# A change to a kernel

A Trainium2 kernel in Tile for eight cores. Each change is traced through the code before it is run; then its result is given, and at the end why.

## The inputs

From the reference program:

~~~python
kernel_name = 'mk_seq_postln_d1_jaxref_r4_0efc3c'
_drawn_inputs = setup_float32
def setup_float32(seed: int=0):
    np.random.seed(seed)
    _w = jnp.asarray
    def _L0_attn_setup():
        import jax, jax.numpy as jnp
        import numpy as np
        key = jax.random.key(0)
        ks = jax.random.split(key, 6)
        B, T, D, N = (8, 1024, 256, 16)
        s = 0.02
        return {'x': jax.random.normal(ks[0], (B, T, D), jnp.float32), 'Wd': jax.random.normal(ks[1], (D, D), jnp.float32) * s, 'bd': jnp.zeros((D,), jnp.float32), 'Wb': jax.random.normal(ks[2], (D, N), jnp.float32) * s, 'bb': jnp.zeros((N,), jnp.float32), 'Wc': jax.random.normal(ks[3], (D, N), jnp.float32) * s, 'bc': jnp.zeros((N,), jnp.float32), 'Wo': jax.random.normal(ks[4], (D, D), jnp.float32) * s, 'bo': jnp.zeros((D,), jnp.float32), 'A': jax.random.normal(ks[5], (D, N), jnp.float32) * 0.01}
    _L0_attn_in = _L0_attn_setup()
    def _L0_ffn_setup():
        import jax, jax.numpy as jnp
        import numpy as np
        B, S, H, I, E = (2, 1024, 256, 128, 8)
        key = jax.random.key(0)
        ks = jax.random.split(key, 5)
        scale_h = 1.0 / np.sqrt(H)
        scale_i = 1.0 / np.sqrt(I)
        return {'hidden_states': jax.random.normal(ks[0], (B, S, H), dtype=jnp.float32), 'gate_w': jax.random.normal(ks[1], (E, H), dtype=jnp.float32) * scale_h, 'w_gate': jax.random.normal(ks[2], (E, I, H), dtype=jnp.float32) * scale_h, 'w_up': jax.random.normal(ks[3], (E, I, H), dtype=jnp.float32) * scale_h, 'w_down': jax.random.normal(ks[4], (E, H, I), dtype=jnp.float32) * scale_i}
    _L0_ffn_in = _L0_ffn_setup()
    _d = {'L0_attn_x': _L0_attn_in['x'], 'L0_attn_Wd': _L0_attn_in['Wd'], 'L0_attn_bd': _L0_attn_in['bd'], 'L0_attn_Wb': _L0_attn_in['Wb'], 'L0_attn_bb': _L0_attn_in['bb'], 'L0_attn_Wc': _L0_attn_in['Wc'], 'L0_attn_bc': _L0_attn_in['bc'], 'L0_attn_Wo': _L0_attn_in['Wo'], 'L0_attn_bo': _L0_attn_in['bo'], 'L0_attn_A': _L0_attn_in['A'], 'L0_ffn_gate_w': _L0_ffn_in['gate_w'], 'L0_ffn_w_gate': _L0_ffn_in['w_gate'], 'L0_ffn_w_up': _L0_ffn_in['w_up'], 'L0_ffn_w_down': _L0_ffn_in['w_down']}
    _x0 = _d['L0_attn_x']
    _d['L0_attn_x'] = jax.random.normal(jax.random.fold_in(jax.random.key(0), 1), (4, 1024, 256), dtype=_x0.dtype)
    del _x0
    return _d
def setup_float32(seed=0):
    import zlib
    import numpy as np
    out = dict(_drawn_inputs(seed))
    spreads = {'L0_attn_bd': (0.0, 0.1),
     'L0_attn_bb': (0.0, 0.1),
     'L0_attn_bc': (0.0, 0.1),
     'L0_attn_bo': (0.0, 0.1)}
    factors = {}
    for name, (base, spread) in spreads.items():
        noise = np.random.default_rng([zlib.crc32(name.encode()), seed]).standard_normal(out[name].shape)
        drawn = base * np.exp(spread * noise) if base else spread * noise
        out[name] = jnp.asarray(drawn.astype(out[name].dtype))
    for name, factor in factors.items():
        out[name] = (out[name] * factor).astype(out[name].dtype)
    return out
def setup_inputs():
    return {k: jnp.asarray(v).astype(jnp.bfloat16) for k, v in setup_float32(0).items()}
~~~

## The kernel

This version passes the check below.

~~~python
import math
from concourse import bass, mybir
from concourse.masks import make_identity
from concourse.libnrt import logical_to_physical_core_id, get_dma_mask_from_physical, PhysicalAddress
BF = mybir.dt.bfloat16
F32 = mybir.dt.float32
U32 = mybir.dt.uint32
ACT = mybir.ActivationFunctionType
OP = mybir.AluOpType
AX = mybir.AxisListType
ET = mybir.EngineType
T = 512
D = 256
N = 16
E = 8
I = 128
EPS = 1e-5
BIG = 1e30
L = 80
def input_shard_spec():
    return {"L0_attn_x": (("core_a", "core_b"), None, None)}
def kernel(tc, ins, outs):
    nc = tc.nc
    out = outs[0]
    x = ins["L0_attn_x"]
    Wd, bd = ins["L0_attn_Wd"], ins["L0_attn_bd"]
    Wb, bb = ins["L0_attn_Wb"], ins["L0_attn_bb"]
    Wc, bc = ins["L0_attn_Wc"], ins["L0_attn_bc"]
    Wo, bo, A = ins["L0_attn_Wo"], ins["L0_attn_bo"], ins["L0_attn_A"]
    gw = ins["L0_ffn_gate_w"]
    w_gate, w_up, w_down = ins["L0_ffn_w_gate"], ins["L0_ffn_w_up"], ins["L0_ffn_w_down"]
    def mm(o, l, r, start=True, stop=True):
        nc.tensor.matmul(o, l, r, start=start, stop=stop)
    V, S, G = nc.vector, nc.scalar, nc.gpsimd
    row = lambda h: h[:].rearrange("(a d) -> a d", a=1)
    col = lambda h: h[:].rearrange("(k p) -> p k", p=128)
    kp = lambda h: h[:, :].rearrange("(k p) d -> p k d", p=128)
    with tc.sbuf_pool(name="sb", bufs=1) as sb, tc.psum_pool(name="ps", bufs=1) as ps, tc.tile_pool(name="dr", bufs=1, space=bass.MemoryType.DRAM) as dr:
        def st(shape, dt, name):
            return sb.tile(shape, dt, name=name)
        bank = [ps.tile([128, 512], F32, name=f"bank{i}") for i in range(8)]
        xT = st([128, 2, 2 * T], BF, "xT")
        WoT = st([128, 2, D], BF, "WoT")
        x_tok = st([128, 4, D], BF, "x_tok")
        wgT = st([128, 2, E * I], BF, "wgT")
        wuT = st([128, 2, E * I], BF, "wuT")
        wdT = st([128, E * D], BF, "wdT")
        Wd_sb = st([128, 2, D], BF, "Wd_sb")
        Wo_sb = st([128, 2, D], BF, "Wo_sb")
        AW = st([128, 2, 3, 128], BF, "AW")
        gw_sb = st([E, D], BF, "gw_sb")
        bdb = st([128, 2], BF, "bdb")
        bbb = st([L, 1], BF, "bbb")
        boT = st([128, 2], BF, "boT")
        boB = st([128, D], BF, "boB")
        bcB = st([128, N], BF, "bcB")
        Wsm = st([128, 2, 32], BF, "Wsm")
        with tc.manual_schedule(engines={ET.PE, ET.DVE, ET.Activation, ET.Pool, ET.SP}):
            warm = st([128, 256], F32, "warm")
            V.memset(warm[:], 0.0)
            V.memset(bbb[:], 0.0)
            V.memset(AW[:].rearrange("p a b c -> p (a b c)").bitcast(F32), 0.0)
            H = T // 2
            nc.sync.dma_start_transpose(out=xT[:, :, 0:T], in_=x[0][0:T])
            nc.scalar.dma_start(out=Wd_sb[:], in_=kp(Wd))
            nc.sync.dma_start_transpose(out=xT[:, :, T:2 * T], in_=x[0][T:2 * T])
            nc.scalar.dma_start(out=bdb[:], in_=col(bd))
            nc.scalar.dma_start(out=Wo_sb[:], in_=kp(Wo))
            nc.sync.dma_start(out=bbb[0:N, :], in_=bb[:].rearrange("(p a) -> p a", a=1))
            nc.sync.dma_start(out=bbb[32:48, :], in_=bb[:].rearrange("(p a) -> p a", a=1))
            nc.scalar.dma_start(out=boT[:], in_=col(bo))
            pid = nc.sync.partition_id()
            nc.sync.dma_start(out=x_tok[:], in_=x[0][bass.ds((pid % 2) * T, T)].rearrange("(c p) d -> p c d", p=128))
            nc.sync.dma_start_transpose(out=wgT[:], in_=w_gate[:, :, :].rearrange("e i h -> (e i) h"))
            nc.sync.dma_start_transpose(out=wuT[:], in_=w_up[:, :, :].rearrange("e i h -> (e i) h"))
            nc.sync.dma_start_transpose(out=wdT[:].rearrange("p (o r) -> p o r", o=1), in_=w_down[:, :, :].rearrange("e h i -> (e h) i"))
            nc.gpsimd.dma_start(out=gw_sb[:], in_=gw[:, :])
            nc.gpsimd.dma_start(out=AW[:, :, 1, 0:N], in_=kp(Wb))
            nc.gpsimd.dma_start(out=AW[:, :, 0, 0:N], in_=kp(A))
            identF = st([128, 128], F32, "identF")
            make_identity(nc, identF[:])
            nc.gpsimd.dma_start(out=boB[:], in_=row(bo).to_broadcast([128, D]))
            nc.gpsimd.dma_start(out=Wsm[:, :, 0:N], in_=kp(Wc))
            nc.gpsimd.dma_start(out=bcB[:], in_=row(bc).to_broadcast([128, N]))
            rcv = [st([128, 8, n, D], BF, f"recv{i}") for i, n in enumerate((1, 1, 1, 1))]
            tiny = st([128, 1], F32, "tiny")
            V.memset(tiny[:], 0.0)
            tiny2 = st([128, 2], F32, "tiny2")
            S.activation(tiny2[:, 0:1], tiny[:], ACT.Softplus)
            negD = st([128, 2, 128], BF, "negD")
            V.memset(negD[:].rearrange("p a b -> p (a b)").bitcast(F32), 0.0)
            onep = st([128, 128], BF, "onep")
            V.memset(onep[:], 1.0 / 128)
            one = st([128, H], BF, "one")
            V.memset(one[:], 1.0)
            V.memset(negD[:, 0, 0:N], -1.0 / D)
            V.memset(negD[:, 1, 32:48], -1.0 / D)
            V.memset(negD[:, 1, 64:L], -1.0 / D)
            mhalf = st([128, 4], F32, "mhalf")
            V.memset(mhalf[:], -0.5)
            epsT = st([128, 1], F32, "epsT")
            V.memset(epsT[:], EPS)
            mone = st([48, 1], F32, "mone")
            V.memset(mone[:], -1.0)
            econ = st([48, 1], F32, "econ")
            V.memset(econ[:], math.e)
            warmb = warm[:].bitcast(BF)
            def dummy(n, b):
                for _ in range(n):
                    mm(bank[b][:, :], warmb[:, 0:128], warmb[:, :])
            dummy(6, 7)
            aq = [bank[0][:, 0:H], bank[3][:, 0:H]]
            for q in range(2):
                mm(aq[q], onep[:, :], one[:, :], True, False)
            flagsrc = st([48, 4], F32, "flagsrc")
            V.memset(flagsrc[:], 0.0)
            V.memset(flagsrc[0:N, 0:1], 1.0)
            V.memset(flagsrc[0:N, 3:4], 1.0)
            V.memset(flagsrc[32:48, 1:2], 1.0)
            iota8 = st([128, E], F32, "iota8")
            for e in range(E):
                V.memset(iota8[:, e:e + 1], float(e))
            init = st([L, 1], F32, "init")
            V.memset(init[:], 0.0)
            V.memset(init[64:L, :], 1.0)
            I48 = st([48, N], F32, "I48")
            V.memset(I48[:], 0.0)
            IfP = st([128, 2 * N], F32, "IfP")
            V.memset(IfP[:], 0.0)
            Ifs, IPP = IfP[:, 0:N], IfP[:, N:2 * N]
            vp = nc.vector.partition_id()
            fl = st([48, 2], F32, "fl")
            V.tensor_copy(fl[:, 0:1], flagsrc[:, bass.ds(vp % 2, 1)])
            V.tensor_copy(fl[:, 1:2], flagsrc[:, bass.ds(vp % 2 + 2, 1)])
            vown = (vp % 2) * T
            oh = st([128, 128], BF, "oh")
            V.memset(oh[:], 0.0)
            X = st([128, T], F32, "X")
            V.memset(X[:], 0.0)
            sm = bank[1]
            pb = sm[:, 192:256]
            bdT = st([128, 2], F32, "bdT")
            bbT = st([L, 1], F32, "bbT")
            gsum = st([E, 1], F32, "gsum")
            gmean = st([E, 1], F32, "gmean")
            gwc = st([E, D], F32, "gwc")
            ident = st([128, 128], BF, "ident")
            identB = st([128, 128], BF, "identB")
            IPX = st([128, N], F32, "IPX")
            V.tensor_copy(bdT[:], bdb[:])
            V.memset(IPX[:], 0.0)
            V.tensor_copy(ident[:], identF[:])
            V.tensor_reduce(gsum[:], gw_sb[:], AX.X, OP.add)
            V.tensor_copy(AW[:, :, 2, 32:48], AW[:, :, 1, 0:N])
            V.tensor_scalar(gmean[:], gsum[:], 1.0 / D, None, op0=OP.mult)
            V.tensor_copy(I48[0:N, :], identF[0:N, 0:N])
            V.tensor_copy(I48[32:48, :], identF[32:48, 32:48])
            V.tensor_copy(AW[:, :, 0, 32:48], AW[:, :, 0, 0:N])
            V.tensor_scalar(gwc[:], gw_sb[:], gmean[:], None, op0=OP.subtract)
            sp = [st([128, 2, T], BF, "sp0"), st([128, 2, T], BF, "sp1")]
            nB = st([L, T], F32, "nB")
            b1 = st([L, T], F32, "b1")
            def delta(dst, k, toks):
                for j in range(2):
                    mm(dst, Wd_sb[:, j, k * 128:(k + 1) * 128], xT[:, j, toks], j == 0, j == 1)
            def soft(src, h, k, sl):
                S.activation(sp[h][:, k, sl], src, ACT.Softplus, bias=bdT[:, k:k + 1], scale=1.0)
            qs = [slice(0, H), slice(H, T)]
            ownT = st([128, 2, T], BF, "ownT")
            Wlo = st([128, 2, 16], BF, "Wlo")
            pS = st([128, 24], F32, "pS")
            pgS = st([128, 16], F32, "pgS")
            bog = pS[:, 16:24]
            ghi = Wsm[:, :, 16:24]
            pg = pgS[:].rearrange("p (k e) -> p k e", k=2)
            pw = pS[:, 0:16].rearrange("p (k e) -> p k e", k=2)
            sA = st([48, 1], F32, "sA")
            fsA = st([48, 2], F32, "fsA")
            nmA = st([48, 1], F32, "nmA")
            eA = st([48, 1], F32, "eA")
            eA1 = st([48, 1], F32, "eA1")
            V.tensor_scalar(bbT[:], bbb[:], -1.0, None, op0=OP.mult)
            V.tensor_copy(IPP[64:L, :], identF[64:L, 64:L])
            pcs = [(0, 0, 0), (0, 1, 0), (0, 0, 1), (1, 0, 0), (1, 1, 0), (0, 1, 1), (1, 0, 1), (1, 1, 1)]
            def piece(i):
                h, k, q = pcs[i]
                d = bank[4 + i % 4][:, 0:H]
                delta(d, k, slice(h * T + q * H, h * T + q * H + H))
                soft(d, h, k, qs[q])
            for i in range(5):
                piece(i)
            for k in range(2):
                mm(pb[:, 40:41], AW[:, k, 0, :], negD[:, 0, 0:1], k == 0, k == 1)
            V.tensor_copy(nmA[:], pb[0:48, 40:41])
            V.tensor_copy(ownT[:], xT[:, :, bass.ds(vown, T)])
            xb = st([128, 4, D], F32, "xb")
            def ch_xb(c):
                G.tensor_tensor(xb[:, c, :], x_tok[:, c, :], boB[:], op=OP.add)
            bq = [bank[2][:, 0:H], bank[4][:, 0:H]]
            def bmm(i):
                for h in range(2):
                    for j in range(2):
                        mm(bq[i], AW[:, j, 1 + h, :], xT[:, j, slice(h * T + i * H, h * T + i * H + H)], h == 0 and j == 0, h == 1 and j == 1)
            def amm(i):
                for h in range(2):
                    for k in range(2):
                        mm(aq[i], negD[:, h, :], sp[h][:, k, qs[i]], False, h == 1 and k == 1)
            def b_(i):
                V.scalar_tensor_tensor(b1[:, qs[i]], aq[i][0:L, :], -1.0, nB[:, qs[i]], op0=OP.add, op1=OP.mult)
            def scan(i):
                V.tensor_tensor_scan(X[0:L, qs[i]], aq[i][0:L, :], b1[:, qs[i]], init[:] if i == 0 else X[0:L, H - 1:H], OP.mult, OP.add)
            bmm(0)
            V.tensor_scalar(nB[:, qs[0]], bq[0][0:L, :], -1.0, bbT[:], op0=OP.mult, op1=OP.add)
            V.tensor_scalar(identB[:], identF[:], -BIG, None, op0=OP.mult)
            G.tensor_tensor(eA[:], econ[:], nmA[:], op=OP.pow)
            G.tensor_scalar(eA1[:], eA[:], 1.0, None, op0=OP.add)
            G.tensor_tensor(sA[:], eA1[:], mone[:], op=OP.pow)
            G.tensor_scalar(fsA[:], fl[:], sA[:], None, op0=OP.mult)
            ch_xb(0)
            piece(5)
            piece(6)
            amm(0)
            b_(0)
            scan(0)
            piece(7)
            bmm(1)
            S.activation(nB[:, qs[1]], bq[1][0:L, :], ACT.Identity, bias=bbT[:], scale=-1.0)
            amm(1)
            b_(1)
            scan(1)
            for k in range(2):
                nc.tensor.transpose(pb[:, k * 8:8 + k * 8], gwc[:, k * 128:(k + 1) * 128], identF[0:E, 0:E])
            S.activation(pgS[:], pb[:, 0:16], ACT.Identity)
            G.tensor_copy(ghi, pg)
            G.tensor_tensor(Wlo[:, :, 0:8], pg, ghi, op=OP.subtract)
            for o in range(2):
                for k in range(2):
                    mm(bank[6][:, o * 256 + k * 128:o * 256 + k * 128 + 128], Wo_sb[:, k, o * 128:(o + 1) * 128], ident[:])
            S.activation(Ifs[0:48, :], I48[:], ACT.Identity, scale=fsA[:, 0:1])
            S.activation(IPX[0:N, :], I48[0:N, :], ACT.Identity, scale=fsA[0:N, 1:2])
            S.activation(WoT[:], bank[6][:, :].rearrange("p (o d) -> p o d", o=2), ACT.Identity)
            zv = lambda c: (bank[4][:, 0:256], bank[5][:, 0:256], bank[3][:, 0:256], bank[3][:, 256:512])[c]
            def zmm(c):
                for j in range(2):
                    mm(zv(c), ownT[:, j, c * 128:(c + 1) * 128], Wo_sb[:, j, :], j == 0, j == 1)
            CG = st([128, 4, 2 * N], F32, "CG")
            lx = st([128, 4, E], F32, "lx")
            smc = bank[2][:, 256:320].rearrange("p (c f) -> p c f", c=4)
            smg = bank[2][:, 320:384].rearrange("p (c f) -> p c f", c=4)
            def bcast(ap, n):
                return ap.unsqueeze(1).to_broadcast([128, 4, n])
            for c in range(4):
                for j in range(2):
                    mm(smc[:, c, :], ownT[:, j, c * 128:(c + 1) * 128], Wsm[:, j, 0:N], j == 0, j == 1)
            ch_xb(1); ch_xb(2)
            HP = [bank[7][:, 0:2 * N], bank[6][:, 0:2 * N], sm[:, 64:96], sm[:, 96:128]]
            P0 = bank[5][:, 0:N]
            s = st([128, 4], F32, "s")
            v = st([128, 4, D], BF, "v")
            mv = st([128, 4, 2], F32, "mv")
            rh = st([128, 4], F32, "rh")
            xsT = st([128, 4, 2, 128], BF, "xsT")
            mine = st([128, 4, D], BF, "mine")
            lg = st([128, 4, E], F32, "lg")
            mx = st([128, 4, 8], F32, "mx")
            ix = st([128, 4, 8], U32, "ix")
            ixf = st([128, 4], F32, "ixf")
            ohT = st([3 * E, 128], BF, "ohT")
            ohD = dr.tile([3 * E, 128], BF, name="ohD")
            msk = [st([128, 512], BF, f"msk{q}") for q in range(3, 7)]
            nmr2 = st([128, 4], F32, "nmr2")
            dh = st([128, 128], BF, "dh")
            dr = st([128, 128], BF, "dr")
            nb = st([128, 4, E], BF, "nb")
            th = st([128, 4], F32, "th")
            r = st([128, 4], F32, "r")
            nmr = st([128, 4], F32, "nmr")
            xs = st([128, 4, D], BF, "xs")
            bn = st([128, 4, 6], F32, "bn")
            vr = st([128, 4], F32, "vr")
            jk = st([128, 2 * N], F32, "jk")
            zs = st([128, 4, D], F32, "zs")
            def ch_hps(c):
                l = X[:, c * 128:(c + 1) * 128]
                if c == 0:
                    mm(HP[0][:, 0:N], l, Ifs)
                    mm(P0, l, IPP)
                else:
                    mm(HP[c], l, IfP[:, :])
            def ch_carry():
                mm(HP[0][:, N:2 * N], X[:, T - 1:T].to_broadcast([128, 128]), IPX[:, :])
            def ch_s(c):
                V.tensor_tensor_reduce(jk[:], HP[c], CG[:, c, :], 1.0, 0.0, OP.mult, OP.add, s[:, c:c + 1])
            def ch_v_dve(c):
                V.scalar_tensor_tensor(v[:, c, :], zv(c), s[:, c:c + 1], xb[:, c, :], op0=OP.mult, op1=OP.add)
            def ch_zs(c):
                S.activation(zs[:, c, :], zv(c), ACT.Identity, scale=s[:, c:c + 1])
            def ch_vadd(c):
                G.tensor_tensor(v[:, c, :], zs[:, c, :], xb[:, c, :], op=OP.add)
            def ch_stat(c):
                V.bn_stats(bn[:, c, :], v[:, c, :])
                V.bn_aggr(mv[:, c, :], bn[:, c, :])
                V.tensor_scalar(vr[:, c:c + 1], mv[:, c, 1:2], 4.0, 4.0 * EPS, op0=OP.mult, op1=OP.add)
            def ch_ix(c, n=1):
                for q in range(c, c + n):
                    V.max_index(ix[:, q, :], mx[:, q, :], lg[:, q, :])
                V.tensor_copy(ixf[:, c:c + n], ix[:, c:c + n, 0])
                V.tensor_tensor(nb[:, c:c + n, :], iota8[:].unsqueeze(1).to_broadcast([128, n, E]), ixf[:, c:c + n].unsqueeze(2).to_broadcast([128, n, E]), op=OP.not_equal)
            def ch_pow(c0, n):
                G.tensor_tensor(rh[:, c0:c0 + n], vr[:, c0:c0 + n], mhalf[:, 0:n], op=OP.pow)
            def ch_tanh(c):
                S.activation(th[:, c:c + 1], mx[:, c, 0:1], ACT.Tanh, scale=rh[:, c:c + 1])
            def ch_r(c, n=1):
                V.scalar_tensor_tensor(r[:, c:c + n], th[:, c:c + n], 1.0, rh[:, c:c + n], op0=OP.add, op1=OP.mult)
            def ch_nmr(c, n):
                V.scalar_tensor_tensor(nmr[:, c:c + n], mv[:, c:c + n, 0], -1.0, r[:, c:c + n], op0=OP.mult, op1=OP.mult)
            def ch_xs(c):
                V.tensor_scalar(xs[:, c, :], v[:, c, :], mv[:, c, 0:1], r[:, c:c + 1], op0=OP.subtract, op1=OP.mult)
            def ch_xs_act(c):
                S.activation(xs[:, c, :], v[:, c, :], ACT.Identity, bias=nmr[:, c:c + 1], scale=r[:, c:c + 1])
            def ch_T(c):
                for k in range(2):
                    mm(sm[:, 256 + k * 128:384 + k * 128], xs[:, c, k * 128:(k + 1) * 128], ident[:] if c else dr[:])
            def ch_Tc(c):
                S.activation(xsT[:, c, :, :], sm[:, 256:512].rearrange("p (k t) -> p k t", k=2), ACT.Identity)
            gu_banks = [(bank[5], bank[6]), (bank[4], bank[7])]
            acc_bank = [bank[0], bank[3], bank[0], bank[3]]
            hs = {}
            def gu_g(k, mid=None):
                c, g = k // 2, k % 2
                ub, gb = gu_banks[(k + 1) % 2]
                for e in range(4):
                    ee = 4 * g + e
                    if e == 2 and mid:
                        mid()
                    oo = gb[:, e * 128:(e + 1) * 128]
                    for j in range(2):
                        mm(oo, wgT[:, j, ee * 128:(ee + 1) * 128], xsT[:, c, j, :], j == 0, 3 <= k < 7 and j == 1)
                    if k < 3 or k == 7:
                        mm(oo, nb[:, c, ee:ee + 1].to_broadcast([128, 128]), identB[:], False, True)
                sg = st([128, 512], BF, f"sg{k}")
                S.activation(sg[:], gb[:, :], ACT.Silu)
                hs[k] = (st([128, 512], BF, f"h{k}"), sg, ub)
            def ubv(k, e):
                ub = gu_banks[(k + 1) % 2][0]
                return bank[2][:, e * 128 - 256:e * 128 - 128] if k == 7 and e >= 2 else ub[:, e * 128:(e + 1) * 128]
            def gu_u(k):
                c, g = k // 2, k % 2
                for e in range(4):
                    ee = 4 * g + e
                    for j in range(2):
                        mm(ubv(k, e), wuT[:, j, ee * 128:(ee + 1) * 128], xsT[:, c, j, :], j == 0, j == 1)
            def smul(k):
                sg = hs[k][1]
                V.tensor_tensor(sg[:], sg[:], msk[k - 3][:], op=OP.mult)
            def hmul(k):
                h, sg, ub = hs[k]
                if k < 7:
                    V.tensor_tensor(h[:], ub[:, :], sg[:], op=OP.mult)
                else:
                    V.tensor_tensor(h[:, 0:256], ub[:, 0:256], sg[:, 0:256], op=OP.mult)
                    V.tensor_tensor(h[:, 256:512], bank[2][:, 0:256], sg[:, 256:512], op=OP.mult)
            def down(k):
                c, g = k // 2, k % 2
                for e in range(4):
                    ee = 4 * g + e
                    if ee == 0:
                        mm(acc_bank[c][:, 0:256], dg[:, c, :], v[:, c, :], True, False)
                    mm(acc_bank[c][:, 0:256], hs[k][0][:, e * 128:(e + 1) * 128], wdT[:, ee * 256:(ee + 1) * 256], False, ee == 7)
            dg = st([128, 4, 128], BF, "dg")
            bnf = st([128, 4, 6], F32, "bnf")
            m2 = st([128, 4, 2], F32, "m2")
            vrf = st([128, 4], F32, "vrf")
            r2 = st([128, 4], F32, "r2")
            def diag(c):
                G.tensor_scalar(dg[:, c, :], ident[:], rh[:, c:c + 1], 2.0, op0=OP.mult, op1=OP.mult)
            def ln_s(c):
                V.bn_stats(bnf[:, c, :], acc_bank[c][:, 0:256])
                V.bn_aggr(m2[:, c, :], bnf[:, c, :])
            def ln_c(c):
                V.bn_aggr(m2[:, c, :], bnf[:, c, :])
                V.tensor_scalar(vrf[:, c:c + 1], m2[:, c, 1:2], EPS, None, op0=OP.add)
                G.tensor_tensor(r2[:, c:c + 1], vrf[:, c:c + 1], mhalf[:, 0:1], op=OP.pow)
            def ln_a(c):
                ln_s(c)
                V.tensor_scalar(vrf[:, c:c + 1], m2[:, c, 1:2], EPS, None, op0=OP.add)
                G.tensor_tensor(r2[:, c:c + 1], vrf[:, c:c + 1], mhalf[:, 0:1], op=OP.pow)
            def ln_b_act(c):
                G.tensor_scalar(nmr2[:, c:c + 1], m2[:, c, 0:1], r2[:, c:c + 1], -1.0, op0=OP.mult, op1=OP.mult)
                S.activation(mine[:, c, :], acc_bank[c][:, 0:256], ACT.Identity, bias=nmr2[:, c:c + 1], scale=r2[:, c:c + 1])
            def ln_b(c):
                V.tensor_scalar(mine[:, c, :], acc_bank[c][:, 0:256], m2[:, c, 0:1], r2[:, c:c + 1], op0=OP.subtract, op1=OP.mult)
            def ln_last(c):
                ln_s(c)
                S.activation(vrf[:, c:c + 1], m2[:, c, 1:2], ACT.Sqrt, bias=epsT[:])
                V.reciprocal(r2[:, c:c + 1], vrf[:, c:c + 1])
                ln_b(c)
            V.tensor_tensor(CG[:, :, 0:N], smc, bcast(bcB[:], N), op=OP.add)
            dummy(1, 0)
            ch_hps(0)
            V.tensor_tensor(CG[:, 0, N:2 * N], P0, CG[:, 0, 0:N], op=OP.mult)
            zmm(0)
            ch_carry()
            for d in range(2):
                n = 0
                for o in range(2):
                    for rr in (Wsm[:, o, 16:24], Wlo[:, o, 0:8]):
                        mm(pb[:, 16 + d * 8:24 + d * 8], WoT[:, o, d * 128:(d + 1) * 128], rr, n == 0, n == 3)
                        n += 1
            n = 0
            for k in range(2):
                for rr in (Wsm[:, k, 16:24], Wlo[:, k, 0:8]):
                    mm(pb[:, 32:40], boT[:, k:k + 1].to_broadcast([128, 128]), rr, n == 0, n == 3)
                    n += 1
            S.activation(pS[:], pb[:, 16:40], ACT.Identity)
            S.activation(tiny2[:, 1:2], tiny[:], ACT.Silu)
            G.tensor_copy(Wsm[:, :, 24:32], pw)
            G.tensor_tensor(Wlo[:, :, 8:16], pw, Wsm[:, :, 24:32], op=OP.subtract)
            ch_xb(3)
            ch_s(0); ch_v_dve(0); ch_stat(0); ch_pow(0, 1)
            zmm(1); zmm(2)
            dummy(1, 0)
            ch_hps(1)
            for c in range(4):
                for j in range(2):
                    l = ownT[:, j, c * 128:(c + 1) * 128]
                    mm(smg[:, c, :], l, Wsm[:, j, 16:32], j == 0, False)
                    mm(smg[:, c, :], l, Wlo[:, j, :], False, j == 1)
            ch_hps(2); ch_hps(3)
            V.tensor_tensor(CG[:, 1:4, N:2 * N], CG[:, 1:4, 0:N], HP[0][:, N:2 * N].unsqueeze(1).to_broadcast([128, 3, N]), op=OP.mult)
            V.tensor_tensor(lx[:], smg[:, :, 0:8], bcast(bog, E), op=OP.add)
            ch_s(1); ch_zs(1); ch_vadd(1)
            V.scalar_tensor_tensor(lg[:, 0, :], smg[:, 0, 8:16], s[:, 0:1], lx[:, 0, :], op0=OP.mult, op1=OP.add)
            V.max(mx[:, 0, :], lg[:, 0, :])
            ch_tanh(0)
            V.tensor_scalar(xs[:, 0, :], v[:, 0, :], mv[:, 0, 0:1], None, op0=OP.subtract)
            V.tensor_scalar(dh[:], ident[:], rh[:, 0:1], None, op0=OP.mult)
            V.max_index(ix[:, 0, :], mx[:, 0, :], lg[:, 0, :])
            dummy(2, 0)
            zmm(3)
            ch_s(2)
            V.scalar_tensor_tensor(dr[:], dh[:], th[:, 0:1], dh[:], op0=OP.mult, op1=OP.add)
            ch_s(3)
            ch_zs(2); ch_zs(3); ch_vadd(2)
            ch_T(0); ch_Tc(0)
            V.bn_stats(bn[:, 1, :], v[:, 1, :])
            V.tensor_copy(ixf[:, 0:1], ix[:, 0:1, 0])
            V.tensor_tensor(lg[:, 1:4, :], smg[:, 1:4, 8:16], s[:, 1:4].unsqueeze(2).to_broadcast([128, 3, E]), op=OP.mult)
            V.tensor_tensor(nb[:, 0, :], iota8[:], ixf[:, 0:1].to_broadcast([128, E]), op=OP.not_equal)
            V.bn_aggr(mv[:, 1, :], bn[:, 1, :])
            V.tensor_tensor(lg[:, 1:4, :], lg[:, 1:4, :], lx[:, 1:4, :], op=OP.add)
            V.tensor_scalar(vr[:, 1:2], mv[:, 1, 1:2], 4.0, 4.0 * EPS, op0=OP.mult, op1=OP.add)
            ch_pow(1, 1)
            ch_vadd(3); diag(0)
            V.max(mx[:, 1, :], lg[:, 1, :])
            V.bn_stats(bn[:, 2, :], v[:, 2, :])
            V.max(mx[:, 2, :], lg[:, 2, :])
            V.max(mx[:, 3, :], lg[:, 3, :])
            V.bn_aggr(mv[:, 2, :], bn[:, 2, :])
            ch_tanh(1)
            V.max_index(ix[:, 1, :], mx[:, 1, :], lg[:, 1, :])
            V.max_index(ix[:, 2, :], mx[:, 2, :], lg[:, 2, :])
            V.max_index(ix[:, 3, :], mx[:, 3, :], lg[:, 3, :])
            gu_g(0); gu_u(0)
            V.tensor_copy(ixf[:, 1:4], ix[:, 1:4, 0])
            V.tensor_tensor(oh[:, 0:24].rearrange("p (c e) -> p c e", c=3), iota8[:].unsqueeze(1).to_broadcast([128, 3, E]), ixf[:, 1:4].unsqueeze(2).to_broadcast([128, 3, E]), op=OP.is_equal)
            def masks():
                mm(bank[2][:, 384:512], oh[:], ident[:])
                V.tensor_copy(ohT[:], bank[2][0:3 * E, 384:512])
                nc.sync.dma_start(out=ohD[:], in_=ohT[:])
                for q in range(4):
                    nc.sync.dma_start(out=msk[q][:], in_=ohD[(q + 1) * 4:(q + 2) * 4, :].rearrange("(o e) t -> o (e t)", o=1).to_broadcast([128, 512]))
            ch_r(1); ch_xs(1)
            hmul(0)
            gu_g(1); masks()
            V.tensor_tensor(nb[:, 1:4:2, :], iota8[:].unsqueeze(1).to_broadcast([128, 2, E]), ixf[:, 1:4:2].unsqueeze(2).to_broadcast([128, 2, E]), op=OP.not_equal)
            V.bn_stats(bn[:, 3, :], v[:, 3, :])
            V.bn_aggr(mv[:, 3, :], bn[:, 3, :])
            V.tensor_scalar(vr[:, 2:4], mv[:, 2:4, 1], 4.0, 4.0 * EPS, op0=OP.mult, op1=OP.add)
            ch_pow(2, 2); diag(1)
            ch_T(1); ch_Tc(1); gu_u(1); down(0)
            hmul(1)
            ch_tanh(2); ch_tanh(3)
            ch_r(2, 2); ch_nmr(2, 2)
            diag(2); diag(3)
            for w in range(4):
                G.memset(rcv[w][:, 1, 0, 0:2].bitcast(F32), 0.0)
            gu_g(2); ch_xs_act(2); ch_xs_act(3); gu_u(2); down(1)
            gu_g(3); ch_T(2); ch_Tc(2); hmul(2); gu_u(3); ln_a(0); smul(3); down(2)
        of = out[:, :, :].rearrange("a b c -> (a b) c").rearrange("(r c p) d -> p r c d", r=8, p=128)
        with tc.collective(replica_groups=[list(range(8))], shared_outs=[t[:] for t in rcv], sems=4) as cc:
            def send(w, c0, c1, p0=0, p1=128):
                sem = cc.sems[w]
                rv = rcv[w]
                for arm in tc.SwitchCoreId([ET.Pool], n=512):
                    rk = arm.logical % 8
                    base = arm.logical - rk
                    tp = logical_to_physical_core_id(base, arm.node_id_4)
                    tpa = PhysicalAddress.from_phys(tp, node_id=arm.node_id_4)
                    if rk != 0:
                        m = get_dma_mask_from_physical(arm.pa.phys, tp)
                        cc.remote_dma(rv[p0:p1, rk, :, :], mine[p0:p1, c0:c1, :], remote_sem=sem, pid=tpa.pnc, routing_id=tpa.rid, dma_engine_mask=m)
                    else:
                        cc.wait_entry_barrier(synchronizes=[rv[p0:p1, :, :, :]])
                        tot = sum(get_dma_mask_from_physical(logical_to_physical_core_id(base + k, arm.node_id_4), tp).bit_count() for k in range(1, 8))
                        cc.wait_inc(sem, tot, acquire=[rv[p0:p1, 1:8, :, :]])
                with tc.If(pid == 0):
                    for c in range(c0, c1):
                        nc.sync.dma_start(out=of[p0:p1, 1:8, c, :], in_=rv[p0:p1, 1:8, c - c0, :])
            def own(c0, c1):
                nc.scalar.dma_start(out=of[:, 0, c0:c1, :], in_=mine[:, c0:c1, :])
            with tc.manual_schedule(engines={ET.PE, ET.DVE, ET.Activation, ET.Pool, ET.SP}):
                gu_g(4); hmul(3); gu_u(4); ln_b_act(0); own(0, 1); send(0, 0, 1); down(3)
                smul(4)
                gu_g(5); ch_T(3); ch_Tc(3); hmul(4); gu_u(5); ln_a(1); down(4)
                smul(5)
                gu_g(6); hmul(5); gu_u(6); ln_b_act(1); own(1, 2); send(1, 1, 2); down(5)
                smul(6)
                V.bn_stats(bnf[:, 2, :], acc_bank[2][:, 0:256])
                gu_g(7); hmul(6); gu_u(7); ln_c(2); down(6); hmul(7)
                S.activation(tiny2[:, 0:1], epsT[:], ACT.Sqrt)
                ln_b(2); own(2, 3); send(2, 2, 3)
                down(7)
                ln_last(3)
                own(3, 4)
                send(3, 3, 4)
~~~

## The check

Each version is built for the chip and then run in the instruction-level simulator with its race detector on. The run must end, and the outputs must be finite and agree with the reference within bounds. A version can fail by a data race, a semaphore race, a deadlock, NaN or inf, wrong values, a read of memory that it has not written, or a refusal by the build. The simulator fills memory that was never written with NaN and refuses most reads of bytes that still belong to an earlier tile. Tile gives a tile its slot at its first write; tiles of one tag take their slots in the order in which the code first writes them, while other ready work may be reordered; a deadlock over slots is found when the kernel is built.

## Change 1, to the kernel above

~~~diff
--- before.py
+++ after.py
@@ -150,13 +150,15 @@
             V.tensor_copy(bdT[:], bdb[:])
             V.memset(IPX[:], 0.0)
             V.tensor_copy(ident[:], identF[:])
+            identH = st([128, 128], BF, "identH")
+            V.tensor_scalar(identH[:], identF[:], 0.5, None, op0=OP.mult)
             V.tensor_reduce(gsum[:], gw_sb[:], AX.X, OP.add)
             V.tensor_copy(AW[:, :, 2, 32:48], AW[:, :, 1, 0:N])
             V.tensor_scalar(gmean[:], gsum[:], 1.0 / D, None, op0=OP.mult)
             V.tensor_copy(I48[0:N, :], identF[0:N, 0:N])
             V.tensor_copy(I48[32:48, :], identF[32:48, 32:48])
             V.tensor_copy(AW[:, :, 0, 32:48], AW[:, :, 0, 0:N])
-            V.tensor_scalar(gwc[:], gw_sb[:], gmean[:], None, op0=OP.subtract)
+            V.tensor_scalar(gwc[:], gw_sb[:], gmean[:], 0.5, op0=OP.subtract, op1=OP.mult)
             sp = [st([128, 2, T], BF, "sp0"), st([128, 2, T], BF, "sp1")]
             nB = st([L, T], F32, "nB")
             b1 = st([L, T], F32, "b1")
@@ -300,14 +302,13 @@
             def ch_stat(c):
                 V.bn_stats(bn[:, c, :], v[:, c, :])
                 V.bn_aggr(mv[:, c, :], bn[:, c, :])
-                V.tensor_scalar(vr[:, c:c + 1], mv[:, c, 1:2], 4.0, 4.0 * EPS, op0=OP.mult, op1=OP.add)
             def ch_ix(c, n=1):
                 for q in range(c, c + n):
                     V.max_index(ix[:, q, :], mx[:, q, :], lg[:, q, :])
                 V.tensor_copy(ixf[:, c:c + n], ix[:, c:c + n, 0])
                 V.tensor_tensor(nb[:, c:c + n, :], iota8[:].unsqueeze(1).to_broadcast([128, n, E]), ixf[:, c:c + n].unsqueeze(2).to_broadcast([128, n, E]), op=OP.not_equal)
             def ch_pow(c0, n):
-                G.tensor_tensor(rh[:, c0:c0 + n], vr[:, c0:c0 + n], mhalf[:, 0:n], op=OP.pow)
+                G.scalar_tensor_tensor(rh[:, c0:c0 + n], mv[:, c0:c0 + n, 1], EPS, mhalf[:, 0:n], op0=OP.add, op1=OP.pow)
             def ch_tanh(c):
                 S.activation(th[:, c:c + 1], mx[:, c, 0:1], ACT.Tanh, scale=rh[:, c:c + 1])
             def ch_r(c, n=1):
@@ -320,7 +321,7 @@
                 S.activation(xs[:, c, :], v[:, c, :], ACT.Identity, bias=nmr[:, c:c + 1], scale=r[:, c:c + 1])
             def ch_T(c):
                 for k in range(2):
-                    mm(sm[:, 256 + k * 128:384 + k * 128], xs[:, c, k * 128:(k + 1) * 128], ident[:] if c else dr[:])
+                    mm(sm[:, 256 + k * 128:384 + k * 128], xs[:, c, k * 128:(k + 1) * 128], identH[:] if c else dr[:])
             def ch_Tc(c):
                 S.activation(xsT[:, c, :, :], sm[:, 256:512].rearrange("p (k t) -> p k t", k=2), ACT.Identity)
             gu_banks = [(bank[5], bank[6]), (bank[4], bank[7])]
@@ -373,18 +374,16 @@
             vrf = st([128, 4], F32, "vrf")
             r2 = st([128, 4], F32, "r2")
             def diag(c):
-                G.tensor_scalar(dg[:, c, :], ident[:], rh[:, c:c + 1], 2.0, op0=OP.mult, op1=OP.mult)
+                G.tensor_scalar(dg[:, c, :], ident[:], rh[:, c:c + 1], None, op0=OP.mult)
             def ln_s(c):
                 V.bn_stats(bnf[:, c, :], acc_bank[c][:, 0:256])
                 V.bn_aggr(m2[:, c, :], bnf[:, c, :])
             def ln_c(c):
                 V.bn_aggr(m2[:, c, :], bnf[:, c, :])
-                V.tensor_scalar(vrf[:, c:c + 1], m2[:, c, 1:2], EPS, None, op0=OP.add)
-                G.tensor_tensor(r2[:, c:c + 1], vrf[:, c:c + 1], mhalf[:, 0:1], op=OP.pow)
+                G.scalar_tensor_tensor(r2[:, c:c + 1], m2[:, c, 1:2], EPS, mhalf[:, 0:1], op0=OP.add, op1=OP.pow)
             def ln_a(c):
                 ln_s(c)
-                V.tensor_scalar(vrf[:, c:c + 1], m2[:, c, 1:2], EPS, None, op0=OP.add)
-                G.tensor_tensor(r2[:, c:c + 1], vrf[:, c:c + 1], mhalf[:, 0:1], op=OP.pow)
+                G.scalar_tensor_tensor(r2[:, c:c + 1], m2[:, c, 1:2], EPS, mhalf[:, 0:1], op0=OP.add, op1=OP.pow)
             def ln_b_act(c):
                 G.tensor_scalar(nmr2[:, c:c + 1], m2[:, c, 0:1], r2[:, c:c + 1], -1.0, op0=OP.mult, op1=OP.mult)
                 S.activation(mine[:, c, :], acc_bank[c][:, 0:256], ACT.Identity, bias=nmr2[:, c:c + 1], scale=r2[:, c:c + 1])
@@ -396,10 +395,9 @@
                 V.reciprocal(r2[:, c:c + 1], vrf[:, c:c + 1])
                 ln_b(c)
             V.tensor_tensor(CG[:, :, 0:N], smc, bcast(bcB[:], N), op=OP.add)
-            dummy(1, 0)
             ch_hps(0)
+            zmm(0)
             V.tensor_tensor(CG[:, 0, N:2 * N], P0, CG[:, 0, 0:N], op=OP.mult)
-            zmm(0)
             ch_carry()
             for d in range(2):
                 n = 0
@@ -416,40 +414,40 @@
             S.activation(tiny2[:, 1:2], tiny[:], ACT.Silu)
             G.tensor_copy(Wsm[:, :, 24:32], pw)
             G.tensor_tensor(Wlo[:, :, 8:16], pw, Wsm[:, :, 24:32], op=OP.subtract)
-            ch_xb(3)
-            ch_s(0); ch_v_dve(0); ch_stat(0); ch_pow(0, 1)
+            ch_s(0); ch_v_dve(0); ch_stat(0); ch_pow(0, 1); ch_xb(3)
             zmm(1); zmm(2)
-            dummy(1, 0)
             ch_hps(1)
             for c in range(4):
                 for j in range(2):
                     l = ownT[:, j, c * 128:(c + 1) * 128]
                     mm(smg[:, c, :], l, Wsm[:, j, 16:32], j == 0, False)
                     mm(smg[:, c, :], l, Wlo[:, j, :], False, j == 1)
+            dummy(2, 0)
             ch_hps(2); ch_hps(3)
+            V.tensor_tensor(lx[:], smg[:, :, 0:8], bcast(bog, E), op=OP.add)
             V.tensor_tensor(CG[:, 1:4, N:2 * N], CG[:, 1:4, 0:N], HP[0][:, N:2 * N].unsqueeze(1).to_broadcast([128, 3, N]), op=OP.mult)
-            V.tensor_tensor(lx[:], smg[:, :, 0:8], bcast(bog, E), op=OP.add)
+            V.scalar_tensor_tensor(lg[:, 0, :], smg[:, 0, 8:16], s[:, 0:1], lx[:, 0, :], op0=OP.mult, op1=OP.add)
             ch_s(1); ch_zs(1); ch_vadd(1)
-            V.scalar_tensor_tensor(lg[:, 0, :], smg[:, 0, 8:16], s[:, 0:1], lx[:, 0, :], op0=OP.mult, op1=OP.add)
             V.max(mx[:, 0, :], lg[:, 0, :])
             ch_tanh(0)
             V.tensor_scalar(xs[:, 0, :], v[:, 0, :], mv[:, 0, 0:1], None, op0=OP.subtract)
-            V.tensor_scalar(dh[:], ident[:], rh[:, 0:1], None, op0=OP.mult)
+            V.tensor_scalar(dh[:], identH[:], rh[:, 0:1], None, op0=OP.mult)
             V.max_index(ix[:, 0, :], mx[:, 0, :], lg[:, 0, :])
-            dummy(2, 0)
+            dummy(1, 0)
             zmm(3)
             ch_s(2)
             V.scalar_tensor_tensor(dr[:], dh[:], th[:, 0:1], dh[:], op0=OP.mult, op1=OP.add)
             ch_s(3)
             ch_zs(2); ch_zs(3); ch_vadd(2)
-            ch_T(0); ch_Tc(0)
+            ch_T(0)
+            S.activation(xsT[:, 0, 0, :], sm[:, 256:384], ACT.Identity)
+            V.tensor_copy(xsT[:, 0, 1, :], sm[:, 384:512])
             V.bn_stats(bn[:, 1, :], v[:, 1, :])
             V.tensor_copy(ixf[:, 0:1], ix[:, 0:1, 0])
             V.tensor_tensor(lg[:, 1:4, :], smg[:, 1:4, 8:16], s[:, 1:4].unsqueeze(2).to_broadcast([128, 3, E]), op=OP.mult)
             V.tensor_tensor(nb[:, 0, :], iota8[:], ixf[:, 0:1].to_broadcast([128, E]), op=OP.not_equal)
             V.bn_aggr(mv[:, 1, :], bn[:, 1, :])
             V.tensor_tensor(lg[:, 1:4, :], lg[:, 1:4, :], lx[:, 1:4, :], op=OP.add)
-            V.tensor_scalar(vr[:, 1:2], mv[:, 1, 1:2], 4.0, 4.0 * EPS, op0=OP.mult, op1=OP.add)
             ch_pow(1, 1)
             ch_vadd(3); diag(0)
             V.max(mx[:, 1, :], lg[:, 1, :])
@@ -462,8 +460,6 @@
             V.max_index(ix[:, 2, :], mx[:, 2, :], lg[:, 2, :])
             V.max_index(ix[:, 3, :], mx[:, 3, :], lg[:, 3, :])
             gu_g(0); gu_u(0)
-            V.tensor_copy(ixf[:, 1:4], ix[:, 1:4, 0])
-            V.tensor_tensor(oh[:, 0:24].rearrange("p (c e) -> p c e", c=3), iota8[:].unsqueeze(1).to_broadcast([128, 3, E]), ixf[:, 1:4].unsqueeze(2).to_broadcast([128, 3, E]), op=OP.is_equal)
             def masks():
                 mm(bank[2][:, 384:512], oh[:], ident[:])
                 V.tensor_copy(ohT[:], bank[2][0:3 * E, 384:512])
@@ -471,12 +467,13 @@
                 for q in range(4):
                     nc.sync.dma_start(out=msk[q][:], in_=ohD[(q + 1) * 4:(q + 2) * 4, :].rearrange("(o e) t -> o (e t)", o=1).to_broadcast([128, 512]))
             ch_r(1); ch_xs(1)
+            V.tensor_copy(ixf[:, 1:4], ix[:, 1:4, 0])
+            V.tensor_tensor(oh[:, 0:24].rearrange("p (c e) -> p c e", c=3), iota8[:].unsqueeze(1).to_broadcast([128, 3, E]), ixf[:, 1:4].unsqueeze(2).to_broadcast([128, 3, E]), op=OP.is_equal)
             hmul(0)
             gu_g(1); masks()
             V.tensor_tensor(nb[:, 1:4:2, :], iota8[:].unsqueeze(1).to_broadcast([128, 2, E]), ixf[:, 1:4:2].unsqueeze(2).to_broadcast([128, 2, E]), op=OP.not_equal)
             V.bn_stats(bn[:, 3, :], v[:, 3, :])
             V.bn_aggr(mv[:, 3, :], bn[:, 3, :])
-            V.tensor_scalar(vr[:, 2:4], mv[:, 2:4, 1], 4.0, 4.0 * EPS, op0=OP.mult, op1=OP.add)
             ch_pow(2, 2); diag(1)
             ch_T(1); ch_Tc(1); gu_u(1); down(0)
             hmul(1)
~~~

### Trace

1. Hunks in order.
(a) A new SBUF tile `identH` [128,128] BF is 0.5 times `identF`. `gwc` gains `op1=mult` by 0.5.
(b) `ch_stat` loses its `vr` line. `ch_pow` becomes a Pool `scalar_tensor_tensor` on `mv[..., 1]`.
(c) `ch_T` uses `identH[:]` for c != 0.
(d) `diag` loses the factor 2.0. `ln_c` and `ln_a` fuse the EPS add into Pool.
(e) `dummy(1, 0)` is removed, `zmm(0)` moves ahead of the P0 product, and `ch_xb(3)` goes after `ch_pow(0, 1)`.
(f) A second `dummy(1, 0)` is removed, `dummy(2, 0)` is added before `ch_hps(2)`, `lx` and `lg[:, 0]` move earlier, `dh` uses `identH`, and a later dummy shrinks to 1.
(g) `ch_Tc(0)` is split into an ACT half and a DVE half, both reading bank 1.
(h) The `vr` lines for chunks 1, 2 and 3 go. The `ixf[:, 1:4]` and `oh` lines move after `ch_xs(1)`.

2. Scale of `rh`. Before, `rh = (4 var + 4 EPS)^-0.5`, which is 0.5/sigma. Now `rh = (var + EPS)^-0.5`, which is 1/sigma, a doubling. Every reader of `rh` must therefore be checked: `ch_tanh`, `ch_r`, `dh` and `diag`.

3. `ch_tanh`: the argument is `mx * rh`. Is `mx` exactly halved? `gwc` is halved, so its transposes into `pb[:, 0:16]` are halved, and so are `pgS`, `ghi` and the low part `Wlo[:, :, 0:8]`. The `WoT` products give half `pw`, and the `boT` products give half `bog`. Then `smg[:, :, 0:8] + bog` gives half `lx`, and `smg[:, :, 8:16] * s` gives the other half term. Every term of `lg` carries the same 0.5, so (L/2)(1/sigma) equals the old L(0.5/sigma). Powers of two also leave the hi/lo split unchanged, barring underflow. `max_index` compares values scaled alike, so the indices stay.

4. `ch_r`: `r = (th + 1) * rh` doubles, and `nmr = -mean * r` doubles. So `xs` for c = 1, 2, 3 is twice as large, through `ch_xs(1)`, `ch_xs_act(2)` and `ch_xs_act(3)`. Each goes through `ch_T(c)` with `identH[:] if c else dr[:]`, which multiplies by 0.5, exact in bf16. `xsT` is the old value. No other line reads `xs`.

5. Chunk 0: `xs[:, 0, :]` is v minus mean, without `r`. `dh = identH * rh` is 0.5/sigma on the diagonal, as before. `dr = dh * th + dh` is unchanged. Does the residual path match? `dg` was ident * 0.5/sigma * 2 and is now ident * 1/sigma. The values agree for all four chunks.

6. First write of `identH`: DVE writes it directly after `ident`, from `identF`, which `make_identity` fills earlier. Its first read is `dh`, long after. The name is new under `st`, with a slot of its own, 256 bytes per partition. `vr` now has no writer. Does any reader remain? `ch_pow` was the only one, and it now reads `mv`. `ln_last` still uses `vrf`, and it writes `vrf[:, 3:4]` by the Sqrt activation before the `reciprocal`.

7. `G.scalar_tensor_tensor(rh, mv[:, c0:c0+n, 1], EPS, mhalf[:, 0:n], add, pow)`. The operands are SBUF only, so the GpSimd ban on PSUM that the Trainium skill states in "PSUM — Partial Sum Buffer" is not met; `m2` in `ln_a` and `ln_c` is SBUF too. Shapes: for (0,1) and (1,1) all are [128,1], and for (2,2) all are [128,2]. The order is (in0 + EPS) then pow by in1 = -0.5, which is right. Pool already runs `pow` with two tensors, and an add with an immediate. Whether this two-op form is accepted on Pool, the Trainium skill does not say; this stays a residual risk for H.

8. Is `mv` ready for each `ch_pow`? For 0, `ch_stat(0)` runs `bn_aggr` before. For 1, `V.bn_aggr(mv[:, 1, :], ...)` precedes `ch_pow(1, 1)`. For (2,2), `mv[:, 2, :]` comes from the earlier aggregation and `mv[:, 3, :]` from the line just above. The DVE-to-Pool edge comes from Tile's access tracking. In `ln_c(2)`, `bnf[:, 2, :]` is written by the separate `bn_stats` before `gu_g(7)`.

9. `zmm(0)` ahead of the P0 product: it writes `bank[4][:, 0:256]`, while P0 is `bank[5][:, 0:N]`. The banks differ. Bank 4's last reader, the `nB` activation on `bq[1]`, comes earlier in the program. P0 is overwritten only by `zmm(1)` into `bank[5]`, which still follows `V.tensor_tensor(CG[:, 0, N:2 * N], P0, ...)`. That write-after-read edge remains.

10. Dummies on bank 0: `aq[0]` there was last read by `scan(0)`. The next useful write is `down(0)`, whose first matmul has start True. `dummy(2, 0)` and `dummy(1, 0)` both precede it, so no open group in bank 0 loses its bits. The smg loop has closed with stop on bank 2, and `ch_hps(2)` goes to bank 1. Removing dummies removes no needed initial write, since they write scratch only.

11. `ch_xb(3)` after `ch_pow(0, 1)` on Pool: `ch_pow(0, 1)` waits for DVE's `ch_stat(0)`, which needs `xb[:, 0, :]`, written long before. `xb[:, 3, :]` is first read by `ch_vadd(3)`, later on Pool. No cycle appears.

12. `lx` and `lg[:, 0]` earlier: `lx` reads smg after its matmul loop, and `bog` after `S.activation(pS[:], ...)`. `lg[:, 0]` reads `s[:, 0:1]`, written by `ch_s(0)` above, and `lx` from two lines before. The CG product still comes before `ch_s(1)`, which reads CG.

13. The split of `ch_Tc(0)`: ACT reads `sm[:, 256:384]` and DVE reads `sm[:, 384:512]`, both in bank 1 on all quadrants. Could these collide? The Trainium skill, in "PSUM — Partial Sum Buffer", counts even read against read on one bank and quadrant as a collision. But both go through the single tile `bank[1]`, and Tile's bank tracker serializes two engines on the same bank within one tensor. DVE's copy then waits for ACT's read; neither half waits on the other in reverse. The two halves fill `xsT[:, 0, 0, :]` and `xsT[:, 0, 1, :]`, all that `gu_g(0)` reads. `ch_T(1)` overwrites the columns later, with both readers tracked.

14. Moved `ixf[:, 1:4]` and `oh`: they read `ix` from the three earlier `max_index` calls. `oh` is read by `masks()`, which is called after `gu_g(1)`, so still later. `nb[:, 1:4:2, :]` reads `ixf` after the move as well. `gu_g(0)` needs only `nb[:, 0, :]`, written before. `ch_r(1)` needs `th` and `rh` for column 1; neither depends on `ixf`.

15. `gwc` with a pointer scalar and an immediate: subtract, then mult by 0.5, in fp32 with SBUF operands. The `nB` line combines one immediate and one pointer in the same way. Nothing illegal is seen.

16. Weighing: the scale algebra closes for all four readers of `rh`, the moved lines keep producer before consumer, and no semaphore line of the collective changes. The riskiest new access is the pair of reads of bank 1 in the split copy, closed by Tile's same-tensor bank serialization over `bank[1]`. What remains open is the acceptance of `G.scalar_tensor_tensor` with `pow`. The forecast is a pass.

Verdict before the run: it passes the check (chance of passing: 82 in 100).

### Result

The version was refused by the build.

~~~text
ValueError: I-396: Engine Pool is invalid for TensorScalarPtr instruction. Must be DVE. A scalar_tensor_tensor runs only on the Vector engine (DVE), and the compiler refuses the program. Use nc.vector.scalar_tensor_tensor
~~~

## Trying a fix

The message refuses a `scalar_tensor_tensor` on Pool: the build names it TensorScalarPtr and allows it only on DVE. Step 7 left that acceptance open. The change put the form in three helpers: `ch_pow`, which writes `rh`, and `ln_c` and `ln_a`, which write `r2`. Each adds `EPS` to a variance and raises it to `mhalf` in one instruction. A repair has to supply the same value without that form, at all three places. Moving it to DVE would give back the work that the change took off DVE, and would rest on a `pow` that no printed DVE line uses. Pool already runs both halves: `eA1` comes from `G.tensor_scalar` with an add immediate, and `sA` from `G.tensor_tensor` with `pow`. The unused `vr` and the columns 0 to 2 of `vrf` can hold the sum.

~~~diff
--- before.py
+++ after.py
@@ -309,5 +309,6 @@
                 V.tensor_tensor(nb[:, c:c + n, :], iota8[:].unsqueeze(1).to_broadcast([128, n, E]), ixf[:, c:c + n].unsqueeze(2).to_broadcast([128, n, E]), op=OP.not_equal)
             def ch_pow(c0, n):
-                G.scalar_tensor_tensor(rh[:, c0:c0 + n], mv[:, c0:c0 + n, 1], EPS, mhalf[:, 0:n], op0=OP.add, op1=OP.pow)
+                G.tensor_scalar(vr[:, c0:c0 + n], mv[:, c0:c0 + n, 1], EPS, None, op0=OP.add)
+                G.tensor_tensor(rh[:, c0:c0 + n], vr[:, c0:c0 + n], mhalf[:, 0:n], op=OP.pow)
             def ch_tanh(c):
                 S.activation(th[:, c:c + 1], mx[:, c, 0:1], ACT.Tanh, scale=rh[:, c:c + 1])
@@ -381,8 +382,10 @@
             def ln_c(c):
                 V.bn_aggr(m2[:, c, :], bnf[:, c, :])
-                G.scalar_tensor_tensor(r2[:, c:c + 1], m2[:, c, 1:2], EPS, mhalf[:, 0:1], op0=OP.add, op1=OP.pow)
+                G.tensor_scalar(vrf[:, c:c + 1], m2[:, c, 1:2], EPS, None, op0=OP.add)
+                G.tensor_tensor(r2[:, c:c + 1], vrf[:, c:c + 1], mhalf[:, 0:1], op=OP.pow)
             def ln_a(c):
                 ln_s(c)
-                G.scalar_tensor_tensor(r2[:, c:c + 1], m2[:, c, 1:2], EPS, mhalf[:, 0:1], op0=OP.add, op1=OP.pow)
+                G.tensor_scalar(vrf[:, c:c + 1], m2[:, c, 1:2], EPS, None, op0=OP.add)
+                G.tensor_tensor(r2[:, c:c + 1], vrf[:, c:c + 1], mhalf[:, 0:1], op=OP.pow)
             def ln_b_act(c):
                 G.tensor_scalar(nmr2[:, c:c + 1], m2[:, c, 0:1], r2[:, c:c + 1], -1.0, op0=OP.mult, op1=OP.mult)
~~~

No `scalar_tensor_tensor` is left on Pool, and both replacements are forms that the kernel already builds there. The sum is written before `pow` reads it, on the same partitions, so each Q7 core reads its own output. `vr` and `vrf` already have their space, and `ln_last` uses only column 3 of `vrf`. The refusal may have hidden a fault elsewhere in the change, such as the split read of bank 1, but Tile orders that pair. A pass is likely. Chance of passing: 91 in 100.

The patched version passed the check.

The pass confirms that the build accepts the EPS add and the `pow` as two Pool instructions, with right values and no race reported; the patched version was not run on a chip. No run tested any hunk alone. The patch cures the fault and keeps both steps off DVE; it gives up only the fusion, at one more Pool instruction per call. The add could also stand on DVE.

## Why change 1 failed

The deciding rule comes from the message: `scalar_tensor_tensor` "runs only on the Vector engine (DVE)". It limits the engine for that instruction, whatever the operands and the arithmetic. Before the change every call of that name was on `V`, and for `ch_pow`, `ln_a` and `ln_c` the multiply or add before the `pow` was on DVE and only the `pow` on Pool.

On a chip. The build refuses this version, so no program exists and nothing reaches a chip.

The trace in hindsight. Step 7 reached the right line and raised the right question, then left it as "a residual risk for H", and the forecast was a pass at 82. It took support from "Pool already runs `pow` with two tensors, and an add with an immediate", which shows `tensor_tensor` and `tensor_scalar` on Pool and nothing of the fused instruction. The printed code hinted at the limit: `b_`, `ch_v_dve`, `ch_r`, `ch_nmr` and the `dr` line all issue `scalar_tensor_tensor` on `V`. The two Pool forms that the step named were what the patched version needed.

Step 9 is too narrow in one place: `zmm(1)` is only the next writer of P0's columns, because `gu_banks` also sends later matmuls to `bank[5]`. Its conclusion on order holds.

To carry over. When a change moves arithmetic to Pool by fusing two operations into `scalar_tensor_tensor`, check the engine that this instruction may run on, because the build accepts it only on the Vector engine; `tensor_tensor` and `tensor_scalar` on Pool are no evidence for it.
